# A change to a kernel

A Trainium2 kernel in raw Bass. Each change is traced through the code before it is run; then its result is given, and at the end why.

## The inputs

From the reference program:

~~~python
kernel_name = 'mk_perceiver_d1_seqx_r4_7c4dc3'
~~~

The reference program's inputs, by name, type and shape:

~~~text
x: float32 [1, 128, 256]
ctx_1024: float32 [1, 12544, 256]
L0_xattn_Wq: float32 [256, 256]
L0_xattn_bq: float32 [256]
L0_xattn_Wk: float32 [256, 256]
L0_xattn_bk: float32 [256]
L0_xattn_Wv: float32 [256, 256]
L0_xattn_bv: float32 [256]
L0_attn_w_ln1: float32 [256]
L0_attn_w_ln2: float32 [256]
L0_attn_W_qkvz: float32 [256, 3072]
L0_attn_W_ba: float32 [256, 16]
L0_attn_conv_w: float32 [2048, 4]
L0_attn_dt_bias: float32 [8]
L0_attn_A_log: float32 [8]
L0_attn_gate_norm_w: float32 [128]
L0_attn_W_out: float32 [1024, 256]
L0_attn_W_router: float32 [256, 8]
L0_attn_W_gate_e: float32 [8, 256, 128]
L0_attn_W_up_e: float32 [8, 256, 128]
L0_attn_W_down_e: float32 [8, 128, 256]
L0_ffn_rw1: float32 [256, 1024]
L0_ffn_rb1: float32 [1024]
L0_ffn_rw2: float32 [1024, 8]
L0_ffn_rb2: float32 [8]
L0_ffn_W1: float32 [8, 256, 1024]
L0_ffn_b1: float32 [8, 1024]
L0_ffn_W2: float32 [8, 1024, 256]
L0_ffn_b2: float32 [8, 256]
~~~

## The kernel

This version passes the check below. Parts that the changes do not touch are left out, as marked.

~~~python
from contextlib import ExitStack
import concourse.bass as bass
from concourse import mybir
P = 128
T = 128
D = 256
DC = D // P
S = 12544
GT = 7
NG = S // P // GT
RING = 4
GK = GT * P
HALF = GK // 2
NC = DC * GT
HK, HV = 4, 8
KEY, VAL = HK * P, HV * P
CONV = 2 * KEY + VAL
NCH = CONV // P
E = 8
FF = 1024
FC = FF // P
SLOTS = 4
LEVELS = 7
CHANNELS = (1, 0, 2, 3)
V_LEVEL = 3
CTX_BANKS = (0, 1, 7, 0)
LN_EPS, RMS_EPS = 1e-5, 1e-6
NORM = 1.0 / 16.0
# ... lines 29 to 31 left out
ALU = mybir.AluOpType
ACT = mybir.ActivationFunctionType
AX = mybir.AxisListType.X
def columns(sizes):
    at, out = 0, {}
    for name, n in sizes:
        out[name] = (at, at + n)
        at += n
    return out, at
EARLY, EARLY_N = columns([
# ... lines 42 to 47 left out
EARLY_CUTS = (0, EARLY["wq"][0], EARLY["wv"][0], EARLY_N)
LATE, LATE_USED = columns([
    ("qkvz", DC * (CONV + VAL)), ("ba", DC * 2 * HV), ("out", HV * D), ("gate", DC * E * P),
    ("up", DC * E * P), ("down", E * D), ("router", DC * E), ("rw1", DC * FF), ("rw2", FC * E)])
EXPERT_N = DC * FF + FC * D
LATE_PARTS = NG - RING
EARLY_SLOTS = 2
PART_N = -(-(LATE_USED + EARLY_SLOTS * EXPERT_N) // LATE_PARTS)
LATE_N = PART_N * LATE_PARTS
assert NG * GK == S
def perceiver(nc, early, late, experts, ctx, bv, b2, out):
    with ExitStack() as stack:
        def sb(name, cols, dt=F32, rows=P):
            return stack.enter_context(nc.sbuf_tensor(name, [rows, cols], dt))
        def sem(name):
            return stack.enter_context(nc.semaphore(name))
        E_sb = sb("early_sb", EARLY_N)
        W_sb = sb("late_sb", LATE_N)
        R1 = sb("ring", RING * GT * D)
        def parts(overlay, name, cols):
            return [overlay.enter_context(nc.sbuf_tensor(f"{name}_{part}", [P, cols], F32R)) for part in ("hi", "lo")]
        with ExitStack() as overlay:
            ctxN = parts(overlay, "ctx", 2 * GT * D)
        late_slots = sb("late_slots", (SLOTS - EARLY_SLOTS) * EXPERT_N)
        with ExitStack() as overlay:
            ctxT = parts(overlay, "ctxT", NC * P)
            G = parts(overlay, "G", D)
            PT = parts(overlay, "probsT", GK)
        R2 = sb("work", 8192)
        bv_sb = R2[0:1, 7296:7552]
        sixteenth = R2[0:1, 7552:7552 + P]
        gateT = R2[0:E, 2048:2048 + P]
        b2_sb = sb("b2_sb", D, rows=E)
        psum = stack.enter_context(nc.psum_tensor("psum", [P, 8, 512], F32))
        bank = [psum[:, i, :] for i in range(8)]
        def early_at(name):
            a, b = EARLY[name]
            return E_sb[:, a:b]
        def late_at(name, **kw):
            a, b = LATE[name]
            return W_sb[:, a:b].rearrange("p (c n) -> p c n", **kw)
        x = early_at("x")
        ident = early_at("ident")
        tri = early_at("tri")
        strict = early_at("strict")
        negmask = early_at("negmask")
        m0 = early_at("m0")
# ... lines 95 to 109 left out
        slots = [W_sb[:, LATE_USED + j * EXPERT_N:LATE_USED + (j + 1) * EXPERT_N] for j in range(EARLY_SLOTS)]
# ... lines 111 to 116 left out
        AW = R1[:, 0:2048].rearrange("p (h a t) -> p h a t", h=HV, a=2)
        DT = R1[:, 2048:3072].rearrange("p (h t) -> p h t", h=HV)
        gstrict = R1[:, 3072:4096].rearrange("p (h t) -> p h t", h=HV)
        X = R1[:, 4096:5120].rearrange("p (h t) -> p h t", h=HV)
        Y = R1[:, 5120:6144].rearrange("p (h t) -> p h t", h=HV)
        Bv = R1[:, 6144:7168].rearrange("p (h t) -> p h t", h=HV)
        qkvT = R2[:, 0:2048].rearrange("p (c t) -> p c t", c=NCH)
        squares = R2[:, 2048:3072].rearrange("p (c t) -> p c t", c=2 * HK)
        zs = R2[:, 3072:4096].rearrange("p (h t) -> p h t", h=HV)
        steps = [R2[:, 4096 + 1024 * i:5120 + 1024 * i].rearrange("p (h t) -> p h t", h=HV) for i in range(2)]
        delta = R2[:, 6144:7168].rearrange("p (h t) -> p h t", h=HV)
        core = R2[:, 7168:8192].rearrange("p (h t) -> p h t", h=HV)
        rawv = core
        tap = gstrict
        coreT = R1[:, 2048:3072].rearrange("p (h t) -> p h t", h=HV)
        gact = R1[:, 0:1024].rearrange("p (e i) -> p e i", e=E)
        prod = R1[:, 1024:2048].rearrange("p (e i) -> p e i", e=E)
        prodT = R1[:, 3072:4096].rearrange("p (e i) -> p e i", e=E)
        relT = R2[:, 0:1024].rearrange("p (c t) -> p c t", c=FC)
        hT = [R2[:, 4096 + 1024 * i:5120 + 1024 * i].rearrange("p (c t) -> p c t", c=FC) for i in range(2)]
        xn = sb("xn", D)
        xT = sb("xT", D)
        QT = R2[:, 6784:7040]
        OT = R2[:, 7040:7296]
        scratch = R2[:, 7680:7936]
        hh = sb("hh", D)
        O = sb("O", D)
        xb = sb("xb", D)
        x1 = sb("x1", D)
        h0, xh = x, xb
        smalls, SMALL_N = columns([
            ("stats", 6), ("mv", 2), ("sd", 2), ("rs", 2), ("qb", 1), ("M", 2), ("mx", 1), ("nb", 1), ("dm", 2),
            ("al", 2), ("rowsum", 2), ("l", 1), ("rl", 1), ("w1p", DC), ("w2p", DC), ("negA", HV), ("beta", HV),
            ("u", HV), ("au", HV), ("sp", HV), ("g", HV), ("ba", 2 * HV), ("n2", 2 * HK), ("kap", HV), ("ki", HK), ("kn", HK), ("eq", HK),
            ("ms", HV), ("f", HV), ("lg", E), ("top", 8), ("w", 2), ("th", 1), ("idf", 8), ("e1", E), ("e2", E),
            ("route", E), ("gate", E), ("eps", 4), ("dummy", 8), ("spare", 2)])
        sm = sb("smalls", SMALL_N)
        topi = sb("topi", 8, U32)
        def s_(name, a=0, b=None):
            lo, hi = smalls[name]
            return sm[:, lo + a:(hi if b is None else lo + b)]
        names = """early_in early3_in rows_in late_in out_done
            consts_set eps_set
            early2_in dve_chain act_chain pool_chain conv_v steps_zeroed y_free credit mx_done dm_done l_done exp_tab m_done y_ident cleared
            ln_var ln_sd ln_xn ln_T ln_xT q_ready q_done g_ready g_done qb_done bv_ready
            ctx_transposed ctxT_hi ctxT_lo ctx_hi ctx_lo probsT_hi scores_ready max_ready exp_done alpha_done probs_transposed probsT_lo pv_done acc_done
            o_T o_copied att_ready
            var1_done sd1_done xz_done xz_T xz_copied ba_done ba_read softplus_in u_ready eau_done ln1p_done g_done2 gs_done
            proj_bank tap0_done conv_done silu_done z_done zs_done
            beta_done sq_done n2_done n2_read kn_in kn_done decay_done dt_done gram_done aw_done vT_done bv_done
            y_init x_T x_init x_done t_mm t_done y_step y_done delta_mm delta_done o_mm osq_done ms_done f_sd f_done core_done core_done2 zo_done raw_v core_T coreT_done
            out_mm h_done hsq_done hsd_done x2_done x2_T x2_copied lg_mm th_in th_done route_done gu_mm gact_done prod_done prod_T prodT_done
            moe_mm x3_done ln3_sd xf_done xf_T xf_copied r1_mm rel_done rel_done2 sc_mm sc_in sc_th gate_done gate_T gateT_done b2_mm acc_init
            h_mm hT_done hT2_done y_mm y_added h0_done""".split()
        s = {n: sem(n) for n in names}
        ctx_in = [sem(f"ctx_in{r}") for r in range(RING)]
        slot_in = [sem(f"slot_in{r}") for r in range(SLOTS)]
        def half(t, c):
            return t[:, c * P:(c + 1) * P]
        block = stack.enter_context(nc.Block())
        @block.sync
        def _(sp):
            def early_part(i, done):
                at = slice(EARLY_CUTS[i], EARLY_CUTS[i + 1])
                sp.dma_start(E_sb[:, at], early[:, at]).then_inc(s[done], 16)
            early_part(0, "early_in")
            early_part(1, "early2_in")
            sp.dma_start(bv_sb[:, :], bv).then_inc(s["rows_in"], 16)
            sp.dma_start(b2_sb[:, :], b2).then_inc(s["rows_in"], 16)
            ctx_g = ctx.rearrange("(p g t) d -> p g (t d)", p=P, g=NG)
            R1g = R1[:, :].rearrange("p (r n) -> p r n", r=RING)
            def group(g, r):
                sp.dma_start(R1g[:, r, :], ctx_g[:, g, :]).then_inc(ctx_in[r], 16)
            def part(i):
                sp.dma_start(W_sb[:, bass.ts(i, PART_N)], late[i, :, :]).then_inc(s["late_in"], 16)
            group(0, 0)
            early_part(2, "early3_in")
            for r in range(1, RING):
                group(r, r)
            with sp.Fori(0, 2) as i:
                for r in range(RING):
                    part(i * RING + r)
                    sp.wait_ge(s["ctx_lo"], i * RING + (r + 1))
                    group(i * RING + (RING + r), r)
            for r in range(2):
                part(2 * RING + r)
                sp.wait_ge(s["ctx_lo"], 2 * RING + r + 1)
                group(3 * RING + r, r)
            sp.wait_ge(s["pv_done"], NG)
            for j in range(EARLY_SLOTS, SLOTS):
                sp.dma_start(slots[j], experts[j - EARLY_SLOTS, :, :]).then_inc(slot_in[j], 16)
            for j in range(SLOTS):
                sp.wait_ge(s["y_mm"], j + 3)
                sp.dma_start(slots[j], experts[SLOTS - EARLY_SLOTS + j, :, :]).then_inc(slot_in[j], 16)
            sp.wait_ge(s["m_done"], 1)
            sp.dma_start(out, O[:, :]).then_inc(s["out_done"], 16)
            sp.wait_ge(s["out_done"], 16)
        @block.gpsimd
        def _(pool):
            nc.gpsimd.memset(s_("eps", 0, 1), LN_EPS).then_inc(s["eps_set"], 1)
            nc.gpsimd.memset(s_("eps", 1, 2), LN_EPS * RMS_EPS).then_inc(s["eps_set"], 1)
            nc.gpsimd.memset(s_("eps", 2, 3), RMS_EPS).then_inc(s["eps_set"], 1)
            nc.gpsimd.memset(s_("eps", 3, 4), 1.0).then_inc(s["eps_set"], 1)
            nc.gpsimd.memset(sixteenth[:, :], NORM).then_inc(s["consts_set"], 1)
            nc.gpsimd.memset(O[:, :], 0.0).then_inc(s["consts_set"], 1)
            nc.gpsimd.memset(s_("l"), 0.0).then_inc(s["consts_set"], 1)
            nc.gpsimd.memset(s_("M", 0, 1), -3e38).then_inc(s["consts_set"], 1)
            def ctx_lo_parts(g, r):
                pool.wait_ge(s["ctx_hi"], g + 1)
                nc.gpsimd.tensor_tensor(ctxNv[1][:, r % 2], ring[:, r], ctxNv[0][:, r % 2], ALU.subtract).then_inc(s["ctx_lo"], 1)
            with pool.Fori(0, 3) as i:
                for j in range(RING):
                    ctx_lo_parts(i * RING + j, j)
            for g in range(3 * RING, NG):
                ctx_lo_parts(g, g % RING)
            pool.wait_ge(s["pv_done"], NG)
            pool.wait_ge(s["early_in"], 16)
            nc.gpsimd.tensor_copy(Y, ident.rearrange("p (a t) -> p a t", a=1).to_broadcast([P, HV, P])).then_inc(s["y_ident"], 1)
            for i in range(2):
                nc.gpsimd.memset(steps[i], 0.0).then_inc(s["steps_zeroed"], 1)
            for b in range(2):
                pool.wait_ge(s["raw_v"], b + 1)
                chunks = slice(2 * HK + 4 * b, 2 * HK + 4 * b + 4)
                for d in range(4):
                    w = conv_w[:, chunks, 3 - d:4 - d].to_broadcast([P, 4, T - d])
                    product = qkvT[:, chunks, :] if d == 0 else tap[:, 4 * b:4 * b + 4, d:T]
                    nc.gpsimd.tensor_tensor(product, rawv[:, 4 * b:4 * b + 4, 0:T - d], w, ALU.mult).then_inc(s["pool_chain"], 1)
                    pool.wait_ge(s["pool_chain"], 6 * b + max(1, 2 * d))
                    if d > 0:
                        nc.gpsimd.tensor_tensor(qkvT[:, chunks, d:T], qkvT[:, chunks, d:T], product, ALU.add)\
                            .then_inc(s["conv_v" if d == 3 else "pool_chain"], 1)
                        pool.wait_ge(s["conv_v"] if d == 3 else s["pool_chain"], b + 1 if d == 3 else 6 * b + 2 * d + 1)
            for lv in range(3, LEVELS):
                pool.wait_ge(s["y_step"], 2 * (lv - 2))
                nc.gpsimd.memset(steps[lv % 2], 0.0).then_inc(s["steps_zeroed"], 1)
        @block.tensor
        def _(pe):
            def transposes(pairs, done):
                for o, i in pairs:
                    last = nc.tensor.transpose(o, i, ident)
                last.then_inc(done, 1)
            def wide(o, lhs, rhs, n=DC):
                for c in range(n):
                    last = nc.tensor.matmul(o, lhs(c), rhs(c), start=(c == 0), stop=(c == n - 1))
                return last
            def ctx_transposes(g, r, quads):
                for q in quads:
                    if q == 3:
                        pe.wait_ge(s["ctxT_lo"], g * 4 + 1)
                    blocks = range(4 * q, min(4 * q + 4, NC))
                    transposes([(bank[CTX_BANKS[q]][:, (b % 4) * P:(b % 4 + 1) * P],
                                 ring[:, r, b % GT, (b // GT) * P:(b // GT + 1) * P]) for b in blocks],
                               s["ctx_transposed"])
# ... lines 270 to 274 left out
            pe.wait_ge(s["consts_set"], 4)
            nc.tensor.matmul(bank[3][:, 0:D], sixteenth[:, :], bv_sb[:, :], start=True, stop=True).then_inc(s["bv_ready"], 1)
            pe.wait_ge(s["ln_xT"], 1)
            for m in range(DC):
# ... lines 279 to 285 left out
            a = EARLY["bk"][0]
            wide(bank[6][:, D:D + 1], lambda c: half(QT, c), lambda c: E_sb[:, a + c:a + c + 1]).then_inc(s["g_ready"], 1)
            def scores(g, first=False):
                if not first:
                    pe.wait_ge(s["exp_done"], g)
                for hf in range(2):
                    pe.wait_ge(s["ctxT_lo"], g * 4 + (3 + hf))
                    terms = [(a, b, c) for a, b in ((0, 0), (1, 0), (0, 1)) for c in range(DC)]
                    for i, (a, b, c) in enumerate(terms):
                        last = nc.tensor.matmul(bank[2 + hf][:, 0:HALF], G[a][:, c * P:(c + 1) * P],
                                                ctxTv[b][:, c, hf * HALF:(hf + 1) * HALF], start=(i == 0), stop=(i == len(terms) - 1))
                last.then_inc(s["scores_ready"], 1)
            def probs_transposes(g, first=False):
                pe.wait_ge(s["exp_done"], g + 1)
                if not first:
                    pe.wait_ge(s["probsT_lo"], g * 2)
                for q, tiles in ((0, range(0, 4)), (1, range(4, 7))):
                    transposes([(bank[4 + q][:, (t % 4) * P:(t % 4 + 1) * P], probs[:, t * P:(t + 1) * P]) for t in tiles],
                               s["probs_transposed"])
# ... lines 305 to 323 left out
            with pe.Fori(0, 3) as i:
                for j in range(RING):
                    g = i * RING + (j + 1)
                    scores(g)
                    r = (j + 2) % RING
                    pe.wait_ge(ctx_in[r], i * 16 + (32 if j >= 2 else 16))
                    ctx_transposes(i * RING + (j + 2), r, range(3))
                    attend(i * RING + j, j)
# ... lines 332 to 346 left out
            def project(i):
                for k in range(4):
                    n = 4 * CHANNELS[i] + k
                    last = wide(bank[1 + i][:, k * P:(k + 1) * P], lambda c: w_qkvz[:, c, n * P:(n + 1) * P], lambda c: half(xT, c))
                last.then_inc(s["proj_bank"], 1)
            def project_z(b):
                wide(bank[5 + b][:, :], lambda c: half(xT, c),
                     lambda c: w_qkvz[:, c, CONV + 512 * b:CONV + 512 * (b + 1)]).then_inc(s["z_done"], 1)
# ... lines 355 to 369 left out
            def lengths(first):
                for c in range(first, first + HK):
                    last = nc.tensor.matmul(bank[0][:, c:c + 1], squares[:, c, :], ones[:, 0:1], start=True, stop=True)
                last.then_inc(s["n2_done"], 1)
            def gram(k, other):
                o = bank[1 + k // 2][:, (k % 2) * 256 + other * P:(k % 2) * 256 + (other + 1) * P]
                return nc.tensor.matmul(o, qkvT[:, HK + k, :], qkvT[:, HK + k if other == 0 else k, :], start=True, stop=True)
# ... lines 377 to 451 left out
            pe.wait_ge(s["x2_copied"], 1)
            wide(bank[1][:, D:D + E], lambda c: half(xT, c), lambda c: w_router[:, c, :]).then_inc(s["lg_mm"], 1)
            def gate_up(b, o, w):
                wide(bank[o + b][:, :], lambda c: half(xT, c), lambda c: w[:, c, 512 * b:512 * (b + 1)]).then_inc(s["gu_mm"], 1)
            def products(b):
                pe.wait_ge(s["prod_done"], 4 * b + 4)
                transposes([(bank[3 + b][:, k * P:(k + 1) * P], prod[:, 4 * b + k, :]) for k in range(4)], s["prod_T"])
            def downs(b):
                pe.wait_ge(s["prodT_done"], b + 1)
                for e in range(4 * b, 4 * b + 4):
                    last = nc.tensor.matmul(bank[0][:, 0:D], prodT[:, e, :], w_down[:, e, :], start=(e == 0), stop=(e == E - 1))
                return last
# ... lines 464 to 470 left out
            last = downs(1)
            last.then_inc(s["moe_mm"], 1)
            pe.wait_ge(s["xf_done"], 1)
            transposes([(half(bank[1], c), half(xn, c)) for c in range(DC)], s["xf_T"])
            pe.wait_ge(s["xf_copied"], 1)
            for n in range(FC):
                last = wide(half(bank[3 + n // 2], n % 2), lambda c: rw1[:, c, n * P:(n + 1) * P], lambda c: half(xT, c))
                if n % 2:
                    last.then_inc(s["r1_mm"], 1)
            for n in range(FC):
                if n % 4 == 0:
                    pe.wait_ge(s["rel_done"], n // 4 + 1)
                if n % 4 == 2:
                    pe.wait_ge(s["rel_done2"], n // 4 + 1)
                last = nc.tensor.matmul(bank[0][:, D:D + E], relT[:, n, :], rw2[:, n, :], start=(n == 0), stop=(n == FC - 1))
            last.then_inc(s["sc_mm"], 1)
            with pe.Fori(0, E // SLOTS) as i:
                for j in range(SLOTS):
                    w1 = slots[j][:, 0:DC * FF].rearrange("p (c n) -> p c n", c=DC)
                    w2 = slots[j][:, DC * FF:EXPERT_N].rearrange("p (c n) -> p c n", c=FC)
                    pe.wait_ge(slot_in[j], i * 16 + (1 if j < EARLY_SLOTS else 16))
                    for b in range(2):
                        for k in range(4):
                            n = 4 * b + k
                            last = wide(bank[3 + 2 * (j % 2) + b][:, k * P:(k + 1) * P], lambda c: w1[:, c, n * P:(n + 1) * P], lambda c: half(xT, c))
                        last.then_inc(s["h_mm"], 1)
                    pe.wait_ge(s["y_free"], i * SLOTS + (j + 1))
                    for n in range(FC):
                        if n == 0:
                            pe.wait_ge(s["hT_done"], i * SLOTS + (j + 1))
                        if n == FC // 2:
                            pe.wait_ge(s["hT2_done"], i * SLOTS + (j + 1))
                        last = nc.tensor.matmul(bank[1 + j % 2][:, 0:D], hT[j % 2][:, n, :], w2[:, n, :], start=(n == 0), stop=(n == FC - 1))
                    last.then_inc(s["y_mm"], 1)
            pe.wait_ge(s["gate_done"], 1)
            nc.tensor.transpose(bank[7][0:E, 0:P], s_("gate"), ident).then_inc(s["gate_T"], 1)
            pe.wait_ge(s["gateT_done"], 1)
            nc.tensor.matmul(bank[0][:, 0:D], gateT[:, :], b2_sb[:, :], start=True, stop=True).then_inc(s["b2_mm"], 1)
        @block.scalar
        def _(act):
            chain = [0]
            def link(ins):
                chain[0] += 1
                ins.then_inc(s["act_chain"], 1)
                act.wait_ge(s["act_chain"], chain[0])
            act.wait_ge(s["eps_set"], 4)
            nc.scalar.activation(s_("spare", 0, 1), s_("eps", 3, 4), ACT.Sqrt).then_inc(s["act_chain"], 1)
            chain[0] += 1
            act.wait_ge(s["early_in"], 16)
# ... lines 520 to 524 left out
            for m in range(DC):
                nc.scalar.activation(QT[:, m * P:(m + 1) * P], bank[5][:, m * P:(m + 1) * P], ACT.Identity,
                                     bias=E_sb[:, a + m:a + m + 1]).then_inc(s["q_done"], 1)
            def hi_parts(g, quads, first=False):
                if not first:
                    act.wait_ge(s["scores_ready"], g)
                for q in quads:
                    act.wait_ge(s["ctx_transposed"], g * 4 + (q + 1))
                    n = min(512, NC * P - 512 * q)
                    nc.scalar.activation(ctxT[0][:, 512 * q:512 * q + n], bank[CTX_BANKS[q]][:, 0:n], ACT.Copy).then_inc(s["ctxT_hi"], 1)
            def exps(g, b, first=False):
                act.wait_ge(s["max_ready"], g + 1)
                if not first:
                    act.wait_ge(s["probs_transposed"], g * 2)
                    act.wait_ge(s["acc_done"], g)
                nc.scalar.activation(probs[:, :].rearrange("p (z k) -> p z k", z=2), psum[:, 2:4, 0:HALF], ACT.Exp,
                                     bias=s_("nb"), accum_out=s_("rowsum", b, b + 1)).then_inc(s["exp_done"], 1)
                nc.scalar.activation(s_("al", b, b + 1), s_("dm", b, b + 1), ACT.Exp).then_inc(s["alpha_done"], 1)
            def ctx_hi_parts(g, r, first=False):
                if not first:
                    act.wait_ge(s["pv_done"], g - 1)
                nc.scalar.activation(ctxNv[0][:, r % 2], ring[:, r], ACT.Copy).then_inc(s["ctx_hi"], 1)
            def probs_hi_parts(g, first=False):
                if not first:
                    act.wait_ge(s["pv_done"], g)
                for q, tiles in ((0, 4), (1, 3)):
                    act.wait_ge(s["probs_transposed"], g * 2 + (q + 1))
                    nc.scalar.activation(probsT[0][:, 4 * q:4 * q + tiles, :], bank[4 + q][:, 0:tiles * P].rearrange("p (t q) -> p t q", q=T),
                                         ACT.Copy).then_inc(s["probsT_hi"], 1)
            hi_parts(0, range(4), first=True)
            hi_parts(1, range(3))
# ... lines 556 to 570 left out
            act.wait_ge(s["o_T"], 1)
            nc.scalar.activation(OT[:, :], bank[0][:, 0:D], ACT.Copy).then_inc(s["o_copied"], 1)
            act.wait_ge(s["var1_done"], 1)
            nc.scalar.activation(s_("sd", 0, 1), s_("mv", 1, 2), ACT.Sqrt, bias=s_("eps", 0, 1)).then_inc(s["sd1_done"], 1)
# ... lines 575 to 590 left out
            for i in range(2):
                act.wait_ge(s["conv_done"], i + 1)
                at = slice(4 * CHANNELS[i], 4 * CHANNELS[i] + 4)
                nc.scalar.activation(qkvT[:, at, :], qkvT[:, at, :], ACT.Silu).then_inc(s["silu_done"], 1)
                act.wait_ge(s["silu_done"], i + 1)
                nc.scalar.activation(squares[:, at, :], qkvT[:, at, :], ACT.Square).then_inc(s["sq_done"], 1)
                if i == 0:
                    nc.scalar.activation(s_("beta"), s_("ba", 0, HV), ACT.Tanh, scale=0.5).then_inc(s["beta_done"], 1)
                act.wait_ge(s["proj_bank"], 3 + i)
                nc.scalar.activation(rawv[:, 4 * i:4 * i + 4, :], bank[3 + i][:, :].rearrange("p (h t) -> p h t", h=4), ACT.Copy).then_inc(s["raw_v"], 1)
            for b in range(2):
                act.wait_ge(s["x_T"], b + 1)
                nc.scalar.activation(X[:, 4 * b:4 * b + 4, :], bank[3 + b][:, :].rearrange("p (h t) -> p h t", h=4), ACT.Copy).then_inc(s["x_init"], 1)
            for b in range(2):
                act.wait_ge(s["z_done"], b + 1)
                nc.scalar.activation(zs[:, 4 * b:4 * b + 4, :], bank[5 + b][:, :].rearrange("p (h t) -> p h t", h=4), ACT.Silu).then_inc(s["zs_done"], 1)
            for b in range(2):
                act.wait_ge(s["conv_v"], b + 1)
                at = slice(2 * HK + 4 * b, 2 * HK + 4 * b + 4)
                nc.scalar.activation(qkvT[:, at, :], qkvT[:, at, :], ACT.Silu).then_inc(s["silu_done"], 1)
            act.wait_ge(s["kn_in"], 1)
            link(nc.scalar.activation(s_("kn"), s_("n2", HK, 2 * HK), ACT.Sqrt, bias=s_("eps", 2, 3)))
# ... lines 613 to 618 left out
            for b in range(2):
                act.wait_ge(s["delta_mm"], b + 1)
                nc.scalar.activation(delta[:, 4 * b:4 * b + 4, :], bank[3 + b][:, :].rearrange("p (h t) -> p h t", h=4), ACT.Copy).then_inc(s["delta_done"], 1)
            act.wait_ge(s["o_mm"], 1)
            nc.scalar.activation(squares[:, 0:4, :], bank[5][:, :].rearrange("p (h t) -> p h t", h=4), ACT.Square).then_inc(s["osq_done"], 1)
# ... lines 624 to 648 left out
                                     scale=s_("rs", 0, 1)).then_inc(s["gact_done"], 1)
            for b in range(2):
                act.wait_ge(s["prod_T"], b + 1)
                nc.scalar.activation(prodT[:, 4 * b:4 * b + 4, :], bank[3 + b][:, :].rearrange("p (h t) -> p h t", h=4), ACT.Copy).then_inc(s["prodT_done"], 1)
            act.wait_ge(s["x3_done"], 1)
            nc.scalar.activation(s_("sd", 0, 1), s_("mv", 1, 2), ACT.Sqrt, bias=s_("eps", 0, 1)).then_inc(s["ln3_sd"], 1)
            a = EARLY["rb1"][0]
            for i in (1, 3):
                act.wait_ge(s["r1_mm"], i + 1)
                for n in (2 * i, 2 * i + 1):
                    last = nc.scalar.activation(relT[:, n, :], half(bank[3 + i], n % 2), ACT.Relu, bias=E_sb[:, a + n:a + n + 1])
                last.then_inc(s["rel_done2"], 1)
            act.wait_ge(s["sc_in"], 1)
            nc.scalar.activation(s_("th"), s_("dm", 0, 1), ACT.Tanh, scale=0.5).then_inc(s["sc_th"], 1)
            a = EARLY["b1"][0]
            with act.Fori(0, E // SLOTS) as i:
                for j in range(SLOTS):
                    act.wait_ge(s["h_mm"], i * 8 + (2 * j + 1))
                    act.wait_ge(s["y_mm"], i * SLOTS + (j + 1))
                    for k in range(4):
                        last = nc.scalar.activation(hT[j % 2][:, k, :], bank[3 + 2 * (j % 2)][:, k * P:(k + 1) * P], ACT.Relu,
                                                    bias=E_sb[:, bass.ds(i * (SLOTS * FC) + (a + j * FC + k), 1)])
                    last.then_inc(s["hT_done"], 1)
            act.wait_ge(s["gate_T"], 1)
            nc.scalar.activation(gateT[:, :], bank[7][0:E, 0:P], ACT.Copy).then_inc(s["gateT_done"], 1)
        @block.vector
        def _(dve):
            V = nc.vector
            chain = [0]
            def link(ins):
                chain[0] += 1
                ins.then_inc(s["dve_chain"], 1)
                dve.wait_ge(s["dve_chain"], chain[0])
            def moments(t):
                link(V.bn_stats(s_("stats"), t))
                return V.bn_aggr(s_("mv"), s_("stats"))
            def lo_parts(g, quads):
                for q in quads:
                    dve.wait_ge(s["ctxT_hi"], g * 4 + (q + 1))
                    n = min(512, NC * P - 512 * q)
                    at = slice(512 * q, 512 * q + n)
                    V.tensor_tensor(ctxT[1][:, at], bank[CTX_BANKS[q]][:, 0:n], ctxT[0][:, at], ALU.subtract).then_inc(s["ctxT_lo"], 1)
            V.memset(s_("dummy", 0, 1), 0.0).then_inc(s["y_free"], 2)
            V.memset(s_("dummy", 1, 2), 0.0).then_inc(s["y_mm"], 2)
            V.memset(s_("dummy", 2, 3), 0.0).then_inc(s["acc_done"], 1)
            for j in range(EARLY_SLOTS):
                V.memset(s_("dummy", 3 + j, 4 + j), 0.0).then_inc(slot_in[j], 1)
            dve.wait_ge(s["early_in"], 16)
            moments(x).then_inc(s["ln_var"], 1)
            dve.wait_ge(s["ln_sd"], 1)
            link(V.reciprocal(s_("rs", 0, 1), s_("sd", 0, 1)))
            V.tensor_scalar(xn[:, :], x, s_("mv", 0, 1), s_("rs", 0, 1), ALU.subtract, ALU.mult).then_inc(s["ln_xn"], 1)
            V.tensor_scalar(s_("w1p"), early_at("w_ln1"), 1.0, None, ALU.add).then_inc(s["dve_chain"], 1)
            V.tensor_scalar(s_("w2p"), early_at("w_ln2"), 1.0, None, ALU.add).then_inc(s["dve_chain"], 1)
            chain[0] += 2
            dve.wait_ge(s["ln_T"], 1)
            V.tensor_copy(xT[:, :], bank[4][:, 0:D]).then_inc(s["ln_xT"], 1)
            dve.wait_ge(s["bv_ready"], 1)
            V.tensor_tensor(xb[:, :], bank[3][:, 0:D], x, ALU.add).then_inc(s["g_done"], 1)
            lo_parts(0, range(2))
            dve.wait_ge(s["g_ready"], 1)
            V.tensor_copy(s_("qb"), bank[6][:, D:D + 1]).then_inc(s["g_done"], 1)
            link(V.tensor_copy(G[0][:, :], bank[6][:, 0:D]))
            V.tensor_tensor(G[1][:, :], bank[6][:, 0:D], G[0][:, :], ALU.subtract).then_inc(s["g_done"], 1)
            dve.wait_ge(s["g_done"], 3)
            dve.wait_ge(s["consts_set"], 4)
            def maxima(g, b):
                dve.wait_ge(s["scores_ready"], g + 1)
                V.tensor_reduce(s_("mx"), psum[:, 2:4, 0:HALF], mybir.AxisListType.XY, ALU.max).then_inc(s["mx_done"], 1)
                dve.wait_ge(s["mx_done"], g * 2 + 1)
                V.tensor_scalar(s_("M", 1 - b, 2 - b), s_("mx"), s_("qb"), s_("M", b, b + 1), ALU.add, ALU.max).then_inc(s["mx_done"], 1)
                dve.wait_ge(s["mx_done"], g * 2 + 2)
                V.tensor_tensor(s_("dm", b, b + 1), s_("M", b, b + 1), s_("M", 1 - b, 2 - b), ALU.subtract).then_inc(s["dm_done"], 1)
                V.tensor_tensor(s_("nb"), s_("qb"), s_("M", 1 - b, 2 - b), ALU.subtract).then_inc(s["max_ready"], 1)
            def accumulate(g, b):
                dve.wait_ge(s["pv_done"], g + 1)
                dve.wait_ge(s["acc_done"], g + 1)
                V.scalar_tensor_tensor(O[:, :], O[:, :], s_("al", b, b + 1), bank[6][:, 0:D], ALU.mult, ALU.add).then_inc(s["acc_done"], 1)
            def sums(g, b):
                dve.wait_ge(s["exp_done"], g + 1)
                dve.wait_ge(s["alpha_done"], g + 1)
                dve.wait_ge(s["l_done"], g)
                V.scalar_tensor_tensor(s_("l"), s_("l"), s_("al", b, b + 1), s_("rowsum", b, b + 1), ALU.mult, ALU.add).then_inc(s["l_done"], 1)
            def probs_lo_parts(g):
                for q, tiles in ((0, 4), (1, 3)):
                    dve.wait_ge(s["probsT_hi"], g * 2 + (q + 1))
                    V.tensor_tensor(probsT[1][:, 4 * q:4 * q + tiles, :], bank[4 + q][:, 0:tiles * P].rearrange("p (t q) -> p t q", q=T),
                                    probsT[0][:, 4 * q:4 * q + tiles, :], ALU.subtract).then_inc(s["probsT_lo"], 1)
            lo_parts(0, [2, 3])
            maxima(0, 0)
# ... lines 739 to 764 left out
            link(V.reciprocal(s_("rs"), s_("sd")))
            V.tensor_scalar(xn[:, :], x1[:, :], s_("mv", 0, 1), s_("rs", 1, 2), ALU.subtract, ALU.mult).then_inc(s["xz_done"], 1)
            V.tensor_scalar(h0[:, :], x1[:, :], s_("mv", 0, 1), s_("rs", 0, 1), ALU.subtract, ALU.mult).then_inc(s["h0_done"], 1)
            dve.wait_ge(s["xz_T"], 1)
            for c in range(DC):
# ... lines 770 to 786 left out
            def taps(i):
                dve.wait_ge(s["tap0_done"], i + 1)
                for d in (1, 2, 3):
                    for k in range(4):
                        n = 4 * CHANNELS[i] + k
                        last = V.scalar_tensor_tensor(qkvT[:, n, d:T], bank[1 + i][:, k * P:(k + 1) * P - d], conv_w[:, n, 3 - d:4 - d],
                                                      qkvT[:, n, d:T], ALU.mult, ALU.add)
                        last.then_inc(s["conv_done" if d == 3 and k == 3 else "dve_chain"], 1)
                    chain[0] += 4 if d < 3 else 3
                    dve.wait_ge(s["dve_chain"], chain[0])
# ... lines 797 to 832 left out
                def first(t, b, z):
                    return t[:, 4 * b:4 * b + 4, :].rearrange("p h (n z w) -> p h n z w", z=2, w=bs)[:, :, :, z, :]
                def four(t):
                    return t.rearrange("p (h n w) -> p h n w", h=4, w=bs)
# ... lines 837 to 849 left out
            for b in range(2):
# ... lines 851 to 854 left out
                V.scalar_tensor_tensor(ms, ms, 1.0 / P, s_("eq", 2 * b, 2 * b + 2).rearrange("p (k r) -> p k r", r=1).to_broadcast([P, 2, 2]),
                                       ALU.mult, ALU.add).then_inc(s["ms_done"], 1)
                V.tensor_tensor(core[:, 4 * b:4 * b + 4, :], bank[5 + b][:, :].rearrange("p (h t) -> p h t", h=4), zs[:, 4 * b:4 * b + 4, :],
                                ALU.mult).then_inc(s["zo_done"], 1)
# ... lines 859 to 868 left out
                chain[0] += 1
            dve.wait_ge(s["h0_done"], 1)
            dve.wait_ge(s["out_mm"], 1)
            V.tensor_tensor(hh[:, :], bank[0][:, 0:D], h0[:, :], ALU.add).then_inc(s["h_done"], 1)
            dve.wait_ge(s["h_done"], 1)
            dve.wait_ge(s["x2_T"], 1)
# ... lines 875 to 883 left out
            def gates(out, half_tanh, tanh_done, scale):
                link(V.max(s_("top"), s_("lg")))
                link(V.max_index(topi[:, :], s_("top"), s_("lg")))
                V.tensor_scalar(s_("dm", 0, 1), s_("top", 0, 1), s_("top", 1, 2), scale, ALU.subtract, ALU.mult).then_inc(s[half_tanh], 1)
                link(V.tensor_copy(s_("idf"), topi[:, :]))
                link(V.tensor_scalar(s_("e1"), early_at("iota"), s_("idf", 0, 1), None, ALU.is_equal))
                link(V.tensor_scalar(s_("e2"), early_at("iota"), s_("idf", 1, 2), None, ALU.is_equal))
                dve.wait_ge(s[tanh_done], 1)
                link(V.tensor_scalar(s_("w", 0, 1), s_("th"), 0.5, 0.5, ALU.mult, ALU.add))
                link(V.tensor_scalar(s_("w", 1, 2), s_("th"), -0.5, 0.5, ALU.mult, ALU.add))
                link(V.tensor_scalar(s_("e1"), s_("e1"), s_("w", 0, 1), None, ALU.mult))
                return V.scalar_tensor_tensor(out, s_("e2"), s_("w", 1, 2), s_("e1"), ALU.mult, ALU.add)
# ... lines 896 to 899 left out
            for b in range(2):
                dve.wait_ge(s["gact_done"], b + 1)
                dve.wait_ge(s["gu_mm"], 2 * b + 2)
                for k in range(4):
                    e = 4 * b + k
                    V.scalar_tensor_tensor(prod[:, e, :], gact[:, e, :], s_("route", e, e + 1), bank[5 + b][:, k * P:(k + 1) * P], ALU.mult, ALU.mult)\
                        .then_inc(s["prod_done"], 1)
            dve.wait_ge(s["moe_mm"], 1)
            link(V.tensor_tensor(O[:, :], bank[0][:, 0:D], xh[:, :], ALU.add))
            moments(O[:, :]).then_inc(s["x3_done"], 1)
            dve.wait_ge(s["ln3_sd"], 1)
            link(V.reciprocal(s_("rs", 0, 1), s_("sd", 0, 1)))
            V.tensor_scalar(xn[:, :], O[:, :], s_("mv", 0, 1), s_("rs", 0, 1), ALU.subtract, ALU.mult).then_inc(s["xf_done"], 1)
            dve.wait_ge(s["xf_T"], 1)
            V.tensor_copy(xT[:, :], bank[1][:, 0:D]).then_inc(s["xf_copied"], 1)
            a = EARLY["rb1"][0]
            for i in (0, 2):
                dve.wait_ge(s["r1_mm"], i + 1)
                for n in (2 * i, 2 * i + 1):
                    last = V.tensor_scalar(relT[:, n, :], half(bank[3 + i], n % 2), E_sb[:, a + n:a + n + 1], 0.0, ALU.add, ALU.max)
                last.then_inc(s["rel_done"], 1)
            dve.wait_ge(s["sc_mm"], 1)
            link(V.tensor_tensor(s_("lg"), bank[0][:, D:D + E], early_at("rb2"), ALU.add))
            gates(s_("gate"), "sc_in", "sc_th", 1.0).then_inc(s["gate_done"], 1)
            dve.wait_ge(s["gate_done"], 1)
            a = EARLY["b1"][0]
            gcol = smalls["gate"][0]
            with dve.Fori(0, E // SLOTS) as i:
                for j in range(SLOTS):
                    dve.wait_ge(s["h_mm"], i * 8 + (2 * j + 2))
                    dve.wait_ge(s["y_mm"], i * SLOTS + (j + 1))
                    for k in range(4):
                        last = V.tensor_scalar(hT[j % 2][:, 4 + k, :], bank[4 + 2 * (j % 2)][:, k * P:(k + 1) * P],
                                               E_sb[:, bass.ds(i * (SLOTS * FC) + (a + j * FC + 4 + k), 1)], 0.0, ALU.add, ALU.max)
                    last.then_inc(s["hT2_done"], 1)
                    dve.wait_ge(s["y_mm"], i * SLOTS + (j + 3))
                    V.scalar_tensor_tensor(O[:, :], bank[1 + j % 2][:, 0:D], sm[:, bass.ds(i * SLOTS + (gcol + j), 1)], O[:, :], ALU.mult, ALU.add)\
                        .then_inc(s["y_free"], 1)
                    dve.wait_ge(s["y_free"], i * SLOTS + (j + 3))
            dve.wait_ge(s["b2_mm"], 1)
            V.tensor_tensor(O[:, :], bank[0][:, 0:D], O[:, :], ALU.add).then_inc(s["m_done"], 1)
def _chunks(w):
    k, n = w.shape
    return w.reshape(k // P, P, n).transpose(1, 0, 2).reshape(P, -1)
def _constants():
    import numpy as np
    s, t = np.arange(P)[:, None], np.arange(P)[None, :]
    out = {
        "ident": (s == t), "tri": (s <= t), "strict": (s > t),
        "negmask": np.where(t < s, -1e30, 0.0),
        "m0": (s == 2 * np.arange(P // 2)[None, :]),
        "iota": np.broadcast_to(np.arange(E), (P, E)), "ones": np.ones((P, 1)),
    }
    masks = []
# ... lines 954 to 959 left out
def kernel(**inputs):
# ... lines 961 to 965 left out
    def rows(v):
        return np.broadcast_to(v[None, :], (P, v.shape[0]))
    def cols(v):
        return v.reshape(-1, P).T
    e = dict(c)
# ... lines 971 to 980 left out
    def by_input(w):
        return w.transpose(1, 0, 2).reshape(w.shape[1], -1)
    w1, w2 = a["L0_ffn_W1"], a["L0_ffn_W2"]
# ... lines 984 to 997 left out
    args = [nc.dram_tensor(k, v.shape, mybir.dt.from_np(v.dtype), kind="ExternalInput").ap() for k, v in arrays.items()]
    args.append(nc.dram_tensor("out_0", (1, T, D), F32, kind="ExternalOutput").ap().rearrange("b t d -> (b t) d"))
# ... lines 1000 to 1003 left out
~~~

## The check

Each version is built for the chip and then run in the instruction-level simulator with its race detector on. The run must end, and the outputs must be finite and agree with the reference within bounds. A version can fail by a data race, a semaphore race, a deadlock, NaN or inf, wrong values, a read of memory that it has not written, or a refusal by the build. The simulator fills memory that was never written with NaN and refuses most reads of bytes that still belong to an earlier tile.

## Change 1, to the kernel above

~~~diff
--- before.py
+++ after.py
@@ -63,6 +63,9 @@
             return stack.enter_context(nc.semaphore(name))
         E_sb = sb("early_sb", EARLY_N)
         W_sb = sb("late_sb", LATE_N)
+        with ExitStack() as overlay:
+            w2_hi, h_hi = [overlay.enter_context(nc.sbuf_tensor(name, [P, cols], F32R)) for name, cols in
+                           (("w2_hi", 2 * FC * D), ("h_hi", 2 * FF))]
         R1 = sb("ring", RING * GT * D)
         def parts(overlay, name, cols):
             return [overlay.enter_context(nc.sbuf_tensor(f"{name}_{part}", [P, cols], F32R)) for part in ("hi", "lo")]
@@ -73,10 +76,13 @@
             ctxT = parts(overlay, "ctxT", NC * P)
             G = parts(overlay, "G", D)
             PT = parts(overlay, "probsT", GK)
+        with ExitStack() as overlay:
+            w2_lo, h_lo = [overlay.enter_context(nc.sbuf_tensor(name, [P, cols], F32R)) for name, cols in
+                           (("w2_lo", 2 * FC * D), ("h_lo", 2 * FF))]
         R2 = sb("work", 8192)
         bv_sb = R2[0:1, 7296:7552]
         sixteenth = R2[0:1, 7552:7552 + P]
-        gateT = R2[0:E, 2048:2048 + P]
+        gateT = R2[0:E, 7168:7168 + P]
         b2_sb = sb("b2_sb", D, rows=E)
         psum = stack.enter_context(nc.psum_tensor("psum", [P, 8, 512], F32))
         bank = [psum[:, i, :] for i in range(8)]
@@ -132,8 +138,10 @@
         gact = R1[:, 0:1024].rearrange("p (e i) -> p e i", e=E)
         prod = R1[:, 1024:2048].rearrange("p (e i) -> p e i", e=E)
         prodT = R1[:, 3072:4096].rearrange("p (e i) -> p e i", e=E)
-        relT = R2[:, 0:1024].rearrange("p (c t) -> p c t", c=FC)
-        hT = [R2[:, 4096 + 1024 * i:5120 + 1024 * i].rearrange("p (c t) -> p c t", c=FC) for i in range(2)]
+        relT = R2[:, 6144:7168].rearrange("p (c t) -> p c t", c=FC)
+        h32 = R1[:, 6144:7168].rearrange("p (c t) -> p c t", c=FC)
+        hT = [part[:, :].rearrange("p (z c t) -> p z c t", z=2, c=FC) for part in (h_hi, h_lo)]
+        w2 = [part[:, :].rearrange("p (z c n) -> p z c n", z=2, c=FC) for part in (w2_hi, w2_lo)]
         xn = sb("xn", D)
         xT = sb("xT", D)
         QT = R2[:, 6784:7040]
@@ -167,12 +175,16 @@
             y_init x_T x_init x_done t_mm t_done y_step y_done delta_mm delta_done o_mm osq_done ms_done f_sd f_done core_done core_done2 zo_done raw_v core_T coreT_done
             out_mm h_done hsq_done hsd_done x2_done x2_T x2_copied lg_mm th_in th_done route_done gu_mm gact_done prod_done prod_T prodT_done
             moe_mm x3_done ln3_sd xf_done xf_T xf_copied r1_mm rel_done rel_done2 sc_mm sc_in sc_th gate_done gate_T gateT_done b2_mm acc_init
-            h_mm hT_done hT2_done y_mm y_added h0_done""".split()
+            h_mm w2_hi_done w2_lo_done h_act h_dve h_free h_hi_done h_lo_done y_mm y_added h0_done""".split()
         s = {n: sem(n) for n in names}
         ctx_in = [sem(f"ctx_in{r}") for r in range(RING)]
         slot_in = [sem(f"slot_in{r}") for r in range(SLOTS)]
         def half(t, c):
             return t[:, c * P:(c + 1) * P]
+        def slot_full(i, j):
+            return i * 16 + (1 if j < EARLY_SLOTS else 16)
+        def slot_w2(j):
+            return slots[j][:, DC * FF:EXPERT_N].rearrange("p (c n) -> p c n", c=FC)
         block = stack.enter_context(nc.Block())
         @block.sync
         def _(sp):
@@ -249,6 +261,11 @@
             for lv in range(3, LEVELS):
                 pool.wait_ge(s["y_step"], 2 * (lv - 2))
                 nc.gpsimd.memset(steps[lv % 2], 0.0).then_inc(s["steps_zeroed"], 1)
+            with pool.Fori(0, E // SLOTS) as i:
+                for j in range(SLOTS):
+                    e = i * SLOTS + j
+                    pool.wait_ge(s["w2_hi_done"], e + 1)
+                    nc.gpsimd.tensor_tensor(w2[1][:, j % 2], slot_w2(j), w2[0][:, j % 2], ALU.subtract).then_inc(s["w2_lo_done"], 1)
         @block.tensor
         def _(pe):
             def transposes(pairs, done):
@@ -484,24 +501,31 @@
                     pe.wait_ge(s["rel_done2"], n // 4 + 1)
                 last = nc.tensor.matmul(bank[0][:, D:D + E], relT[:, n, :], rw2[:, n, :], start=(n == 0), stop=(n == FC - 1))
             last.then_inc(s["sc_mm"], 1)
+            def hidden(i, j):
+                w1 = slots[j][:, 0:DC * FF].rearrange("p (c n) -> p c n", c=DC)
+                pe.wait_ge(slot_in[j], slot_full(i, j))
+                for b in range(2):
+                    for k in range(4):
+                        n = 4 * b + k
+                        last = wide(bank[3 + 2 * (j % 2) + b][:, k * P:(k + 1) * P], lambda c: w1[:, c, n * P:(n + 1) * P], lambda c: half(xT, c))
+                    last.then_inc(s["h_mm"], 1)
+            def output(i, j):
+                e = i * SLOTS + j
+                pe.wait_ge(s["y_free"], e + 1)
+                pe.wait_ge(s["w2_lo_done"], e + 1)
+                terms = [(n, a, b) for half_ in (range(4), range(4, FC)) for a, b in ((0, 0), (1, 0), (0, 1)) for n in half_]
+                for t, (n, a, b) in enumerate(terms):
+                    if t % 12 == 0:
+                        pe.wait_ge(s["h_lo_done"], e * 2 + (t // 12 + 1))
+                    last = nc.tensor.matmul(bank[1 + j % 2][:, 0:D], hT[a][:, j % 2, n, :], w2[b][:, j % 2, n, :],
+                                            start=(t == 0), stop=(t == len(terms) - 1))
+                last.then_inc(s["y_mm"], 1)
             with pe.Fori(0, E // SLOTS) as i:
+                hidden(i, 0)
                 for j in range(SLOTS):
-                    w1 = slots[j][:, 0:DC * FF].rearrange("p (c n) -> p c n", c=DC)
-                    w2 = slots[j][:, DC * FF:EXPERT_N].rearrange("p (c n) -> p c n", c=FC)
-                    pe.wait_ge(slot_in[j], i * 16 + (1 if j < EARLY_SLOTS else 16))
-                    for b in range(2):
-                        for k in range(4):
-                            n = 4 * b + k
-                            last = wide(bank[3 + 2 * (j % 2) + b][:, k * P:(k + 1) * P], lambda c: w1[:, c, n * P:(n + 1) * P], lambda c: half(xT, c))
-                        last.then_inc(s["h_mm"], 1)
-                    pe.wait_ge(s["y_free"], i * SLOTS + (j + 1))
-                    for n in range(FC):
-                        if n == 0:
-                            pe.wait_ge(s["hT_done"], i * SLOTS + (j + 1))
-                        if n == FC // 2:
-                            pe.wait_ge(s["hT2_done"], i * SLOTS + (j + 1))
-                        last = nc.tensor.matmul(bank[1 + j % 2][:, 0:D], hT[j % 2][:, n, :], w2[:, n, :], start=(n == 0), stop=(n == FC - 1))
-                    last.then_inc(s["y_mm"], 1)
+                    if j < SLOTS - 1:
+                        hidden(i, j + 1)
+                    output(i, j)
             pe.wait_ge(s["gate_done"], 1)
             nc.tensor.transpose(bank[7][0:E, 0:P], s_("gate"), ident).then_inc(s["gate_T"], 1)
             pe.wait_ge(s["gateT_done"], 1)
@@ -661,14 +685,23 @@
             act.wait_ge(s["sc_in"], 1)
             nc.scalar.activation(s_("th"), s_("dm", 0, 1), ACT.Tanh, scale=0.5).then_inc(s["sc_th"], 1)
             a = EARLY["b1"][0]
+            act.wait_ge(s["moe_mm"], 1)
             with act.Fori(0, E // SLOTS) as i:
                 for j in range(SLOTS):
-                    act.wait_ge(s["h_mm"], i * 8 + (2 * j + 1))
-                    act.wait_ge(s["y_mm"], i * SLOTS + (j + 1))
+                    e = i * SLOTS + j
+                    act.wait_ge(slot_in[j], slot_full(i, j))
+                    act.wait_ge(s["y_mm"], e + 1)
+                    nc.scalar.activation(w2[0][:, j % 2], slot_w2(j), ACT.Copy).then_inc(s["w2_hi_done"], 1)
+                    act.wait_ge(s["h_mm"], e * 2 + 1)
+                    act.wait_ge(s["h_free"], e + 1)
                     for k in range(4):
-                        last = nc.scalar.activation(hT[j % 2][:, k, :], bank[3 + 2 * (j % 2)][:, k * P:(k + 1) * P], ACT.Relu,
+                        last = nc.scalar.activation(h32[:, k, :], bank[3 + 2 * (j % 2)][:, k * P:(k + 1) * P], ACT.Relu,
                                                     bias=E_sb[:, bass.ds(i * (SLOTS * FC) + (a + j * FC + k), 1)])
-                    last.then_inc(s["hT_done"], 1)
+                    last.then_inc(s["h_act"], 1)
+                    act.wait_ge(s["h_act"], e + 1)
+                    nc.scalar.activation(hT[0][:, j % 2, 0:4, :], h32[:, 0:4, :], ACT.Copy).then_inc(s["h_hi_done"], 1)
+                    act.wait_ge(s["h_dve"], e + 1)
+                    nc.scalar.activation(hT[0][:, j % 2, 4:8, :], h32[:, 4:8, :], ACT.Copy).then_inc(s["h_hi_done"], 1)
             act.wait_ge(s["gate_T"], 1)
             nc.scalar.activation(gateT[:, :], bank[7][0:E, 0:P], ACT.Copy).then_inc(s["gateT_done"], 1)
         @block.vector
@@ -924,18 +957,32 @@
             dve.wait_ge(s["gate_done"], 1)
             a = EARLY["b1"][0]
             gcol = smalls["gate"][0]
+            def add_output(i, j):
+                e = i * SLOTS + j
+                dve.wait_ge(s["y_mm"], e + 3)
+                dve.wait_ge(s["y_free"], e + 2)
+                V.scalar_tensor_tensor(O[:, :], bank[1 + j % 2][:, 0:D], sm[:, bass.ds(i * SLOTS + (gcol + j), 1)], O[:, :], ALU.mult, ALU.add)\
+                    .then_inc(s["y_free"], 1)
             with dve.Fori(0, E // SLOTS) as i:
                 for j in range(SLOTS):
-                    dve.wait_ge(s["h_mm"], i * 8 + (2 * j + 2))
-                    dve.wait_ge(s["y_mm"], i * SLOTS + (j + 1))
-                    for k in range(4):
-                        last = V.tensor_scalar(hT[j % 2][:, 4 + k, :], bank[4 + 2 * (j % 2)][:, k * P:(k + 1) * P],
-                                               E_sb[:, bass.ds(i * (SLOTS * FC) + (a + j * FC + 4 + k), 1)], 0.0, ALU.add, ALU.max)
-                    last.then_inc(s["hT2_done"], 1)
-                    dve.wait_ge(s["y_mm"], i * SLOTS + (j + 3))
-                    V.scalar_tensor_tensor(O[:, :], bank[1 + j % 2][:, 0:D], sm[:, bass.ds(i * SLOTS + (gcol + j), 1)], O[:, :], ALU.mult, ALU.add)\
-                        .then_inc(s["y_free"], 1)
-                    dve.wait_ge(s["y_free"], i * SLOTS + (j + 3))
+                    e = i * SLOTS + j
+                    dve.wait_ge(s["h_mm"], e * 2 + 2)
+                    dve.wait_ge(s["y_mm"], e + 1)
+                    for k in range(4, FC):
+                        last = V.tensor_scalar(h32[:, k, :], bank[4 + 2 * (j % 2)][:, (k - 4) * P:(k - 3) * P],
+                                               E_sb[:, bass.ds(i * (SLOTS * FC) + (a + j * FC + k), 1)], 0.0, ALU.add, ALU.max)
+                    last.then_inc(s["h_dve"], 1)
+                    for b in range(2):
+                        at = slice(4 * b, 4 * b + 4)
+                        dve.wait_ge(s["h_hi_done"], e * 2 + (b + 1))
+                        last = V.tensor_tensor(hT[1][:, j % 2, at, :], h32[:, at, :], hT[0][:, j % 2, at, :], ALU.subtract)
+                        last.then_inc(s["h_lo_done"], 1)
+                        if b == 0:
+                            dve.wait_ge(s["h_lo_done"], e * 2 + 1)
+                            V.memset(s_("dummy", 0, 1), 0.0).then_inc(s["h_free"], 1)
+                    if j > 0:
+                        add_output(i, j - 1)
+                add_output(i, SLOTS - 1)
             dve.wait_ge(s["b2_mm"], 1)
             V.tensor_tensor(O[:, :], bank[0][:, 0:D], O[:, :], ALU.add).then_inc(s["m_done"], 1)
 def _chunks(w):
~~~

### Trace

1. The hunks, in order.
 - A new overlay before `R1`: `w2_hi` (2·FC·D = 4096 columns) and `h_hi` (2·FF = 2048), both F32R.
 - A new overlay before `R2`: `w2_lo` and `h_lo`, same sizes. `gateT` moves from R2 column 2048 to 7168.
 - `relT` moves to R2[6144:7168]. `h32` is R1[6144:7168]. `hT` and `w2` become hi/lo pairs with a two-way index z.
 - Semaphores: `hT_done` and `hT2_done` go. `w2_hi_done w2_lo_done h_act h_dve h_free h_hi_done h_lo_done` come in. Helpers `slot_full` and `slot_w2` are added.
 - GpSimd: a loop at its end subtracts `w2` hi from the slot.
 - TensorE: `hidden` and `output`, with hidden one expert ahead within a trip; three split terms per output.
 - ScalarE: waits `moe_mm`, then per expert makes w2 hi, ReLU of chunks 0-3, and the two hi halves of h.
 - VectorE: ReLU of chunks 4-7, two lo halves, an `h_free` increment, `add_output` one expert late.

2. Do the overlays fit? Each holds 4096 + 2048 = 6144 columns. `R1` has RING·GT·D = 4·7·256 = 7168 columns, `R2` has 8192. The released overlay is thus covered by the next tensor in the same manner as `ctxN` under `late_slots`, and no net space is added. `h32` at 6144:7168 of R1 starts just past `h_hi`. `relT` at 6144:7168 of R2 starts just past `h_lo`, and `gateT` at 7168:7296 just past `relT`. No two of the new regions overlap.

3. Can w2 hi overwrite something live in R1? It covers columns 0:4096, where `gact`, `prod` and `prodT` lie. ScalarE runs `act.wait_ge(s["moe_mm"], 1)` first; `moe_mm` is put on the last down matmul, which reads `prodT` after the products were read by the transposes. The Trainium skill's page on the tensor engine says that MATMULs start and end in program order, so the earlier ones are covered. Columns 0:4096 are free. The lo parts cover R2[0:6144], which holds `qkvT`, `squares`, `zs`, `steps`; the mixer's use of those precedes `out_mm`, hence `moe_mm`, and GpSimd waits `w2_hi_done`. This closes on the printed lines, save for the readers in omitted ones.

4. Is each operand legal? The GpSimd subtract reads the slot and `w2[0]`, both SBUF, and writes SBUF, so the bar on GpSimd in PSUM is not touched. ScalarE and VectorE read PSUM banks 3 to 6 and SBUF, with one PSUM tensor input at most per instruction. The y matmul takes F32R on both sides and writes 256 columns, inside a bank.

5. Is slot reuse ordered? `slot_in[j]` for j = 0, 1 is seeded 1 by VectorE, then DMA adds 16; `slot_full(0, j)` = 1 and `slot_full(1, j)` = 17. For j = 2, 3 it is 16, then 32. The refill waits `y_mm >= j + 3`, which with the seed 2 means output j has ended; output j waited `w2_lo_done >= j + 1`, which followed w2 hi of j. Both readers of the slot's w2 and the hidden matmuls precede it. Closed.

6. Who starts the hidden chain? First trip, e = 0. Initial credits in the vector block are `y_free` 2, `y_mm` 2, `acc_done` 1 and `slot_in[j]` 1. No printed or added seed names `h_free`.
 - ScalarE: `slot_in[0] >= 1` met; `y_mm >= 1` met by the seed; w2 hi issued, `w2_hi_done` becomes 1; `h_mm >= 1` met by `hidden(0, 0)`; then `act.wait_ge(s["h_free"], e + 1)` wants `h_free >= 1`.
 - VectorE: `h_mm >= 2` met by `hidden(0, 0)`; `y_mm >= 1` met; four `tensor_scalar` write h32 chunks 4-7, `h_dve` becomes 1; then for b = 0 `dve.wait_ge(s["h_hi_done"], e * 2 + (b + 1))` wants `h_hi_done >= 1`.

7. Where does `h_free` rise? The name is new in this diff, so the lines left out, being untouched, cannot raise it. The only increment is `V.memset(s_("dummy", 0, 1), 0.0).then_inc(s["h_free"], 1)`, placed after the wait for `h_hi_done >= 1`, after the lo subtract of half 0 and after `h_lo_done >= 1`. Where does `h_hi_done` rise? Only in ScalarE's two Copy activations, both after the `h_free >= 1` wait and the ReLU of that same expert. ScalarE at `h_free` needs VectorE's memset; VectorE needs ScalarE's first Copy. Both queues are strict FIFO by the skill's page on the tensor engine, and the waits are in their own streams, so neither can reach past its wait. That is a two-engine cycle at e = 0.

8. Could the count be meant to allow one expert of lead? For e = 1, the wait `h_free >= 2` would be met after two memsets if a first credit existed, one more than the increments by expert 0. With only the memsets, `h_free` after expert 0 is 1. So the threshold presumes a credit of 1 that nothing gives. A middle trip and the last, e = 3 and e = 7, are never reached.

9. What do the other engines do at that time? TensorE completes `hidden(0, 0)` and `hidden(0, 1)`, then in `output(0, 0)` sees `y_free >= 1` met, `w2_lo_done >= 1` met by GpSimd, and stops at `h_lo_done >= 1`, since VectorE never writes it. GpSimd finishes e = 0, then waits `w2_hi_done >= 2`. SP waits `y_mm >= 3` with `y_mm` at 2. No one can raise `h_free`.

10. Does anything fail sooner? `relT` is written over `delta`'s columns after `o_mm` time, when delta is read out. The h32 writes of chunks 4-7 at R1[6656:7168] land on `Bv`, used only in the mixer. The hidden banks 3-6 of experts 0 and 1 are written after the router's first matmuls: bank 3-4 against `rel` reads is separated by `rel_done` and `rel_done2`, which the `sc` matmuls awaited; banks 5 and 6 likewise. No earlier race shows.

11. Weighing: the only fault found is the missing first credit on `h_free`. It stops ScalarE and VectorE against each other at expert 0 on every schedule, and the remaining engines wait behind them. The forecast is a deadlock.

Verdict before the run: it deadlocks (chance of passing: 3 in 100).

### Result

The version deadlocked.

~~~text
DeadlockException: Deadlock detected!
simulate(): machine quiescent with 33 timeline(s) still parked — deadlock:
  core 0 I-1213: parked on SemWait { wait: SyncWait { sync_type: semaphore, id: 242, ant_name: Some("h_lo_done"), wait_mode: sem_ge_reg, wait_value: None, wait_reg: Some("PE_tmp_1210") }, receive_overhead_ns: 29 }
  core 0 I-162: parked on SemWait { wait: SyncWait { sync_type: semaphore, id: 243, ant_name: Some("y_mm"), wait_mode: sem_ge_imm, wait_value: Some(3), wait_reg: None }, receive_overhead_ns: 0 }
  core 0 I-2531: parked on SemWait { wait: SyncWait { sync_type: semaphore, id: 241, ant_name: Some("h_hi_done"), wait_mode: sem_ge_reg, wait_value: None, wait_reg: Some("DVE_tmp_2528") }, receive_overhead_ns: 7 }
~~~

## Trying a fix

Steps 6 to 8 found it: `h_free` has no first credit, so expert 0 wants 1 of a count still 0. The message shows VectorE at `h_hi_done`, TensorE at `h_lo_done` and SP at `y_mm` 3, as they say. `e` is the exact count; beside it, `add_output(i, SLOTS - 1)` left the last `O` unawaited.

~~~diff
--- before.py
+++ after.py
@@ -694,5 +694,5 @@
                     nc.scalar.activation(w2[0][:, j % 2], slot_w2(j), ACT.Copy).then_inc(s["w2_hi_done"], 1)
                     act.wait_ge(s["h_mm"], e * 2 + 1)
-                    act.wait_ge(s["h_free"], e + 1)
+                    act.wait_ge(s["h_free"], e)
                     for k in range(4):
                         last = nc.scalar.activation(h32[:, k, :], bank[3 + 2 * (j % 2)][:, k * P:(k + 1) * P], ACT.Relu,
@@ -984,4 +984,5 @@
                         add_output(i, j - 1)
                 add_output(i, SLOTS - 1)
+            dve.wait_ge(s["y_free"], E + 2)
             dve.wait_ge(s["b2_mm"], 1)
             V.tensor_tensor(O[:, :], bank[0][:, 0:D], O[:, :], ALU.add).then_inc(s["m_done"], 1)
~~~

Expert 0 passes at 0; expert `e` waits for the `e` memsets of the experts before it, each after the lo subtract that read h32 chunks 0-3. The final addition now waits for 2 seeds plus 8 outputs, 10 in all, before it reads `O`; the old loop had such a wait. Both counts are reached without a cycle. What remains is risk in unprinted readers of the overlaid columns and in same-engine reuse of `h32`. Chance of passing: 85 in 100.

The patched version failed with a data race.

~~~text
RaceCondition: Single-core race (core 0)
WRITE(ring) without proper synchronization with prior op READ(ring) which is DVE instruction #346, but this WRITE is only synchronized with DVE instructions through #344.
Prior Instruction I-2535 : DVE TensorTensor wait:S[h_hi_done]>=R[DVE_tmp_2492] out=[dt.float32r@h_lo_set+512:[[2048, 128], [1, 512]]] in=[dt.float32@ring_set+6656:[[7168, 128], [1, 512]], dt.float32r@h_hi_set+512:[[2048, 128], [1, 512]]] op=AluOpType.subtract  update:S[h_lo_done]++1
[cut]
~~~

### A second try, on top of the first

The run shows the deadlock gone; a race that it hid now shows. The prior op is VectorE's lo subtract of half 1, which reads `ring` at 6656, chunks 4 to 7 of `h32`. The text is cut before the writer, but only VectorE's own `tensor_scalar` of the next expert writes there. Its known VectorE point is instruction #344, the half-0 subtract awaited by `h_lo_done >= e * 2 + 1`; #345 is the memset, #346 the read. The wait for `y_mm >= e + 1` reaches only expert `e - 2`, so nothing counts the half-1 subtract of `e - 1`. The single `h32` of the change set this off. A repair can await that subtract before the ReLU: it is increment `e * 2` of `h_lo_done`. ScalarE's chunks are already covered by `h_free`.

~~~diff
--- before.py
+++ after.py
@@ -967,4 +967,5 @@
                 for j in range(SLOTS):
                     e = i * SLOTS + j
+                    dve.wait_ge(s["h_lo_done"], e * 2)
                     dve.wait_ge(s["h_mm"], e * 2 + 2)
                     dve.wait_ge(s["y_mm"], e + 1)
~~~

Before expert `e` VectorE has issued `e * 2` lo subtracts, so the wait is always met from its own earlier work and adds no cycle; at expert 0 it asks for 0. It also orders the next memset of `dummy` behind the last one. The other reused pieces are awaited through `y_mm`, `y_free`, `h_free`, `h_hi_done` and `h_lo_done`. A further race in the later experts or in an unprinted reader remains possible, but none shows in the printed lines. Chance of passing: 85 in 100.

The patched version passed the check.

The run confirms that the three waits together pass the check; the patched version was not run on a chip. They cure both reported faults and keep the change whole. What goes is any overlap of VectorE's ReLU with its own half-1 subtract of the expert before; within a trip, ScalarE's ReLU of chunks 0-3 does not wait for that subtract. No run tested the `y_free` wait alone.

"nothing counts the half-1 subtract of `e - 1`" is false at expert 4: `add_output(i, SLOTS - 1)` already waited for expert 3's output, which awaited that subtract.

## Why change 1 failed

A wait for a count above 0 needs an increment, or a seed, that does not depend on it; the code shows this. The Trainium skill's page on hangs lists unsatisfiable waits as a cause, so a chip would hang too; not run there.

The second rule comes from the race message, whose cut text leaves the writer to be inferred: in this check, queue order on VectorE did not count as order between a read and the next write of the same bytes. No run here shows that a chip would let that write pass the read.

Before the change, `y_mm` with its seed of 2 protected both places: `hT` had two slots, and only TensorE read them.

The trace in hindsight. The forecast of a deadlock was right. Steps 6 and 7 decided it and place VectorE at `h_hi_done`; the message's TensorE and SP lines match step 9, not steps 6 to 8 as the first try has it.

Step 8 is false where it says `h_free >= 2` "would be met after two memsets if a first credit existed". With a credit of 1, one memset makes 2; two memsets are needed without the credit. Its "middle trip" is also wrong: the loop has E // SLOTS = 2 trips, and e = 3 and e = 7 are the last experts of each.

Step 11 found only one fault and missed two places. One is the reuse of `h32` by VectorE, which the second run reported; step 10 looked at what lay in those columns before, not at the next expert's write. The other is the final `V.tensor_tensor(O[:, :], bank[0][:, 0:D], O[:, :], ALU.add)`: change 1 dropped the `y_free` wait after each accumulation, so it read `O` with no wait for the last `add_output`. The patched version restores a wait there; no run reported that place.

Step 4's "read PSUM banks 3 to 6" is incomplete: `add_output` reads banks 1 and 2.

Steps 3 and 10 rest partly on left-out mixer lines for the last uses of `qkvT`, `squares`, `steps`, `delta` and `Bv`. The patched version ran to its end with the race detector on and none of those regions was reported.

To carry over. When a change adds a semaphore that hands a buffer back between two engines, check that the first wait asks for 0, or is met by a seed or by an increment that does not depend on that wait, and recount the later thresholds from there. Also check that each write into a reused slot is ordered, by a wait of its own, by an explicit drain or through other waits, after every earlier read of those bytes, the writing engine's own reads included.
